# A change to a kernel

A Trainium2 kernel in raw Bass. Each change is traced through the code before it is run; then its result is given, and at the end why.

## The inputs

From the reference program:

~~~python
kernel_name = 'mk_xattn_ffn_d1_seqx_r8_256f14'
~~~

The reference program's inputs, by name, type and shape:

~~~text
x: float32 [8, 128, 256]
ctx_2048: float32 [8, 128, 256]
mask_BxS2_bk0: bool [8, 128]
L0_ffn_wa: float32 [256, 16]
L0_ffn_rg: float32 [16, 256, 128]
L0_ffn_rgb: float32 [16, 128]
L0_ffn_rw1: float32 [16, 256, 128]
L0_ffn_rb1: float32 [16, 128]
L0_ffn_rw2: float32 [16, 128, 256]
L0_ffn_rb2: float32 [16, 256]
L0_ffn_sg: float32 [2, 256, 128]
L0_ffn_sgb: float32 [2, 128]
L0_ffn_sw1: float32 [2, 256, 128]
L0_ffn_sb1: float32 [2, 128]
L0_ffn_sw2: float32 [2, 128, 256]
L0_ffn_sb2: float32 [2, 256]
~~~

## The kernel

This version passes the check below. Parts that the changes do not touch are left out, as marked.

~~~python
from contextlib import ExitStack
import concourse.bass as bass
from concourse import mybir
P = 128
F32 = mybir.dt.float32
U8 = mybir.dt.uint8
I32 = mybir.dt.int32
U32 = mybir.dt.uint32
BF16 = mybir.dt.bfloat16
ALU = mybir.AluOpType
ACT = mybir.ActivationFunctionType
AX = mybir.AxisListType
PE = mybir.EngineType.PE
DVE = mybir.EngineType.DVE
EPS = 1e-5
NEG = -1e30
def xattn_moe(nc, x, ctx_mem, mask, wa, rg, rgb, rw1, rb1, rw2, rb2, sg, sgb, sw1, sb1, sw2, sb2, out):
    T, S, D = x.shape
    E, _, F = rg.shape
    SH = sg.shape[0]
    EA = E + SH
    KC = D // P
    HALF = T * P // 2
    SCALE = float(D) ** -0.5
    GROUPS = ((0, 2), (2, 5), (5, T))
    ROUTED_TOGETHER = ((0, 4), (4, 6), (6, T))
    K = 2
    RANKS_READ = 10
    CONSTS = 6
    ROUTED_LOADS = 5 * E // 4 + 2
    XM_BANK = (0, 1, 7, 6)
    PROBS_BANK = (0, 1, 7)
    PROBS_COPIED_BY = ((0, 2, 4, 5, 6, 7), (1, 3))
    GATE_BANK = ((5, 1), (0, 2))
    UP_BANK = ((6, 3), (5, 1))
    DOWN_BANK = (2, 3, 4, 7)
    TURNED_BANK = (4, 7)
    HN_BANK = (0, 1, 7)
    NT = K * T + E - 1
    TILE_NOS = -(-NT // 4) * 4
    RING = 4
    LAST_LAG = 3
    PEELED = 7
    SLOT_RING = 6
    UNROLL = 12
    TURNS = (NT - PEELED) // UNROLL
    assert NT == PEELED + UNROLL * TURNS and UNROLL % RING == 0 and UNROLL % SLOT_RING == 0
    assert S == P and F == P and D == 2 * P and SH == 2 and E % 2 == 0
    stack = ExitStack()
    with stack:
        def sb(name, shape, dt=F32):
            return stack.enter_context(nc.sbuf_tensor(name, shape, dt))
        def sem(name):
            return stack.enter_context(nc.semaphore(name))
        bank = [stack.enter_context(nc.psum_tensor(f"bank{i}", [P, 512], F32)) for i in range(8)]
        ident = sb("ident", [P, P])
        power = sb("power", [P, T])
        ones_row = sb("ones_row", [1, P], BF16)
        zeros = sb("zeros", [P, P])
        expert_no = sb("expert_no", [P, T, E])
        xs = sb("xs", [P, T, D])
        mem = sb("mem", [P, T, D])
        mask_row = sb("mask_row", [1, T * P], U8)
        wa_sb = sb("wa_sb", [P, KC, E])
        bias_rows = sb("bias_rows", [2 * EA, F])
        b2_rows = sb("b2_rows", [EA, D])
        shut_row = sb("shut_row", [1, T * P], BF16)
        stats = sb("stats", [P, T, 6])
        mean_var = sb("mean_var", [P, T, 2])
        var_eps = sb("var_eps", [P, T])
        exp_scale = sb("exp_scale", [P, T])
        neg_scale = sb("neg_scale", [P, T])
        rows = sb("rows", [P, K, T, D + 2])
        share = rows[:, :, :, D + 1:D + 2]
        hn = rows[:, 0, :, 0:D]
        rows_dest = rows[:, :, :, :].bitcast(U32)[:, :, :, D:D + 1]
        xc = rows[:, 1, :, 0:D]
        xm_t = sb("xm_t", [P, T, 4, P])
        row_max = sb("row_max", [P, T])
        neg_max = sb("neg_max", [P, T])
        probs = sb("probs", [P, T, P])
        prob_sum = sb("prob_sum", [P, T])
        prob_inv = sb("prob_inv", [P, T])
        prob_scale = sb("prob_scale", [P, T])
        probs_t = sb("probs_t", [P, T, P])
        acc = sb("acc", [P, T, D])
        stats2 = sb("stats2", [P, T, 6])
        mean_var2 = sb("mean_var2", [P, T, 2])
        var_eps2 = sb("var_eps2", [P, T])
        rstd2 = sb("rstd2", [P, T])
        shift2 = sb("shift2", [P, T])
# ... lines 92 to 106 left out
        before = sb("before", [P, P], BF16)
# ... lines 108 to 124 left out
        w_d = sb("w_d", [P, E, D])
        bias_gu = sb("bias_gu", [P, E, 2 * F])
        slots_in = sb("slots_in", [P, SLOT_RING, D + 2])
        slots_t = sb("slots_t", [P, 2, KC, P])
# ... lines 129 to 134 left out
        slots_dram = nc.dram_tensor("slots_dram", [NT * P, D + 2], F32).ap()
        results_dram = nc.dram_tensor("results_dram", [K * T * P, D], F32).ap()
# ... lines 137 to 149 left out
        w_in = [sem("w_in0"), sem("w_in1")]
        out_done = sem("out_done")
        shut_made = sem("shut_made")
        stat_made = sem("stat_made")
        aggr_made = sem("aggr_made")
        xc_made = sem("xc_made")
        scale1_made = sem("scale1_made")
        scale1_negated = sem("scale1_negated")
        sum_bounded = sem("sum_bounded")
        xm_turned = sem("xm_turned")
        xm_copied = sem("xm_copied")
        scores_made = sem("scores_made")
        max_made = sem("max_made")
        neg_made = sem("neg_made")
        probs_made = sem("probs_made")
        probs_turned = sem("probs_turned")
        probs_copied = [sem("probs_copied_by_act"), sem("probs_copied_by_dve")]
        inv_made = sem("inv_made")
        scale_made = sem("scale_made")
        read_made = sem("read_made")
        h_made = sem("h_made")
        stat2_made = sem("stat2_made")
        aggr2_made = sem("aggr2_made")
        rstd2_made = sem("rstd2_made")
        shift2_made = sem("shift2_made")
        hn_made = [sem("hn_made_even"), sem("hn_made_odd")]
        hn_turned = sem("hn_turned")
        hn_copied = sem("hn_copied")
        logits_made = sem("logits_made")
        best_made = sem("best_made")
        best_no_made = sem("best_no_made")
        route = sem("route")
        gate_exp = sem("gate_exp")
        combine_made = sem("combine_made")
        combine_turned = sem("combine_turned")
        combine_copied = sem("combine_copied")
        bias_turned = sem("bias_turned")
        bias_copied = sem("bias_copied")
        hn_added = sem("hn_added")
        empty_made = sem("empty_made")
        dest_copied = sem("dest_copied")
        pool_waited = sem("pool_waited")
        rows_made = sem("rows_made")
        share_made = sem("share_made")
        slots_cleared = sem("slots_cleared")
        routed_in = sem("routed_in")
        taken_made = sem("taken_made")
        ranks_made = sem("ranks_made")
        slot_made = sem("slot_made")
        tile_expert_made = sem("tile_expert_made")
        slots_sent = sem("slots_sent")
        slots_read = [sem(f"slots_read{j}") for j in range(SLOT_RING)]
        slots_turned = sem("slots_turned")
        slots_copied = sem("slots_copied")
        r_up_made = sem("r_up_made")
        r_biased = sem("r_biased")
        r_gelu_made = sem("r_gelu_made")
        r_y_made = sem("r_y_made")
        r_y_turned = sem("r_y_turned")
        r_y_copied = sem("r_y_copied")
        r_down_made = sem("r_down_made")
        r_out_copied = sem("r_out_copied")
        r_out_sent = [sem(f"r_out_sent{j}") for j in range(RING)]
        picked_in = [[sem(f"picked_in{t}_{k}") for k in range(K)] for t in range(0, T, 2)]
        picked_added = sem("picked_added")
        gate_made = sem("gate_made")
        up_made = sem("up_made")
        gelu_made = sem("gelu_made")
        y_made = sem("y_made")
        first_down_made = sem("first_down_made")
        shared_made = sem("shared_made")
        down_added = sem("down_added")
        block = stack.enter_context(nc.Block())
        def experts_of(engine, n, a, b):
            a, b = a // 4 * 4, -(-b // 4) * 4
            _, values = nc.values_load_multi_w_load_instructions(
                tile_expert[0:1, bass.ds(UNROLL * n + a, b - a)], engines=(engine,), min_val=0, max_val=E - 1,
                skip_runtime_bounds_check_because="tile_expert is a minimum with E - 1 of counts")
            return dict(zip(range(a, b), values))
        def logits_bank(t):
            return bank[2 + [a <= t < b for a, b in ROUTED_TOGETHER].index(True)]
        @block.sync
        def _(sp):
            for g, (a, b) in enumerate(GROUPS):
                sp.dma_start(xs[:, a:b, :], x[a:b].rearrange("t p d -> p t d")).then_inc(x_in[g], 16)
                sp.dma_start(mem[:, a:b, :], ctx_mem[a:b].rearrange("t p d -> p t d")).then_inc(mem_in[g], 16)
                if g == 0:
                    sp.dma_start(mask_row[:, :], mask.rearrange("(o t) m -> o (t m)", o=1)).then_inc(mask_in, 16)
            sp.dma_start(wa_sb[:, :, :], wa.rearrange("(c p) e -> p c e", p=P)).then_inc(small_in, 16)
            for row, src in ((0, rgb), (E, sgb), (EA, rb1), (EA + E, sb1)):
                sp.dma_start(bias_rows[row:row + src.shape[0], :], src).then_inc(small_in, 16)
            sp.dma_start(b2_rows[0:E, :], rb2).then_inc(small_in, 16)
            sp.dma_start(b2_rows[E:EA, :], sb2).then_inc(small_in, 16)
            def load_expert(j, g, w1, w2):
                sp.dma_start(wg[:, j, :, :], g.rearrange("o (c p) f -> p (o c) f", p=P)).then_inc(w_in[j], 16)
                sp.dma_start(wu[:, j, :, :], w1.rearrange("o (c p) f -> p (o c) f", p=P)).then_inc(w_in[j], 16)
                sp.dma_start(wd[:, j, :], w2.rearrange("o f d -> f (o d)")).then_inc(w_in[j], 16)
            for j in range(SH):
                load_expert(j, sg[j:j + 1], sw1[j:j + 1], sw2[j:j + 1])
            sp.wait_ge(empty_made, 3)
            sp.dma_start(slots_dram.rearrange("(i p) d -> p i d", p=P),
                         empty[:, :].rearrange("p (o d) -> p o d", o=1).broadcast_to([P, NT, D + 2])
                         ).then_inc(slots_cleared, 16)
            for e in range(0, E, 4):
                for c in range(KC):
                    sp.dma_start(w_gu[:, c, e:e + 4, 0:F],
                                 rg[e:e + 4, c * P:(c + 1) * P, :].rearrange("e p f -> p e f")).then_inc(routed_in, 16)
                    sp.dma_start(w_gu[:, c, e:e + 4, F:2 * F],
                                 rw1[e:e + 4, c * P:(c + 1) * P, :].rearrange("e p f -> p e f")).then_inc(routed_in, 16)
                sp.dma_start(w_d[:, e:e + 4, :], rw2[e:e + 4].rearrange("e f d -> f e d")).then_inc(routed_in, 16)
            for half, src in enumerate((rgb, rb1)):
                sp.dma_start(bias_gu[:, :, half * F:(half + 1) * F],
                             src.rearrange("(o e) f -> o e f", o=1).broadcast_to([P, E, F])).then_inc(routed_in, 16)
            def read_slots(n, c):
                t = UNROLL * n + c
                sp.dma_start(slots_in[:, c % SLOT_RING, :],
                             slots_dram[bass.ds(t * P, P), :]).then_inc(slots_read[c % SLOT_RING], 16)
            sp.wait_ge(slots_sent, 16 * K * T)
            for c in range(SLOT_RING):
                read_slots(0, c)
            turns, rest = divmod(NT - SLOT_RING, UNROLL)
            with sp.Fori(0, turns) as n:
                for c in range(SLOT_RING, SLOT_RING + UNROLL):
                    sp.wait_ge(r_y_made, UNROLL * n + c - SLOT_RING + 1)
                    sp.wait_ge(dest_copied, UNROLL * n + c - SLOT_RING + 1)
                    read_slots(n, c)
            for c in range(NT - rest, NT):
                sp.wait_ge(r_y_made, c - SLOT_RING + 1)
                sp.wait_ge(dest_copied, c - SLOT_RING + 1)
                read_slots(0, c)
            for j in range(RING):
                sp.wait_ge(r_out_sent[j], 16 * len(range(j, NT, RING)))
            for t in range(0, T, 2):
                for k in range(K):
                    sp.dma_start(picked[:, k, t:t + 2, :],
                                 results_dram[(k * T + t) * P:(k * T + t + 2) * P, :].rearrange("(t p) d -> p t d", p=P)
                                 ).then_inc(picked_in[t // 2][k], 16)
            for t in range(0, T, 2):
                sp.wait_ge(picked_added, K * (t + 2))
                sp.dma_start(out[t:t + 2].rearrange("t p d -> p t d"), acc[:, t:t + 2, :]).then_inc(out_done, 16)
            sp.wait_ge(out_done, 16 * T // 2)
        @block.gpsimd
        def _(pool):
            pool.memset(ident[:, :], 0.0).then_inc(ident_made, 1)
            pool.wait_ge(ident_made, 1)
            pool.affine_select(out=ident[:, :], in_=ident[:, :], compare_op=ALU.not_equal, fill=1.0, base=0,
                               pattern=[[-1, P]], channel_multiplier=1).then_inc(ident_made, 1)
            pool.memset(power[:, :], -0.5).then_inc(power_made, 1)
            pool.memset(ones_row[:, :], 1.0).then_inc(ones_made, 1)
            pool.memset(empty[:, 0:D], 0.0).then_inc(empty_made, 1)
            pool.memset(empty[:, :].bitcast(U32)[:, D:D + 1], K * T * P).then_inc(empty_made, 1)
            pool.memset(empty[:, D + 1:D + 2], 0.0).then_inc(empty_made, 1)
            pool.wait_ge(power_made, 1)
            def inverse_deviation(mv, ve, rs, mv_sem, ve_sem, rs_sem, a, b, by):
                pool.wait_ge(mv_sem, b)
                pool.tensor_scalar(ve[:, a:b], mv[:, a:b, 1], EPS, by, ALU.add, ALU.mult).then_inc(ve_sem, 1)
                pool.wait_ge(ve_sem, b // 2)
                pool.tensor_tensor(rs[:, a:b], ve[:, a:b], power[:, a:b], ALU.pow).then_inc(rs_sem, 1)
            for t in range(0, T, 2):
                inverse_deviation(mean_var, var_eps, exp_scale, aggr_made, eps_made, scale1_made, t, t + 2, float(D))
                pool.wait_ge(scale1_made, t // 2 + 1)
                pool.tensor_scalar(neg_scale[:, t:t + 2], exp_scale[:, t:t + 2], -1.0, None,
                                   ALU.mult).then_inc(scale1_negated, 1)
            pool.iota(expert_no[:, :, :], pattern=[[0, T], [1, E]], base=0, channel_multiplier=0,
                      allow_small_or_imprecise_dtypes=True).then_inc(consts, 1)
            pool.memset(combine[:, :, E:EA], 1.0).then_inc(consts, 1)
            pool.memset(ones[:, :], 1.0).then_inc(consts, 1)
            pool.wait_ge(consts, 3)
            pool.affine_select(out=before[:, :], in_=ones[:, :], compare_op=ALU.is_gt, fill=0.0, base=0,
                               pattern=[[1, P]], channel_multiplier=-1).then_inc(consts, 1)
            pool.iota(fill_mark[:, :, :], pattern=[[0, E], [P, T]], base=0, channel_multiplier=0,
                      allow_small_or_imprecise_dtypes=True).then_inc(consts, 1)
            pool.iota(tile_no[:, :, :], pattern=[[1, TILE_NOS], [0, E]], base=0, channel_multiplier=0,
                      allow_small_or_imprecise_dtypes=True).then_inc(consts, 1)
            pool.iota(rows_dest, pattern=[[P, K * T]], base=0, channel_multiplier=1).then_inc(rows_made, 1)
            for t in range(0, T, 2):
                inverse_deviation(mean_var2, var_eps2, rstd2, aggr2_made, eps2_made, rstd2_made, t, t + 2, 1.0)
            for t in range(T):
                pool.wait_ge(hn_made[t % 2], t // 2 + 1)
                pool.tensor_tensor(acc[:, t, :], acc[:, t, :], hn[:, t, :], ALU.add).then_inc(hn_added, 1)
            pool.wait_ge(slots_cleared, 16)
            pool.wait_ge(rows_made, 1 + T)
            pool.wait_ge(share_made, K)
            pool.wait_ge(slot_made, 1)
            for t in range(T):
                for k in range(K):
                    pool.indirect_dma_start(
                        out=slots_dram[:, :], out_offset=bass.IndirectOffsetOnAxis(ap=slot[:, k, t:t + 1], axis=0),
                        in_=rows[:, k, t, :], in_offset=None).then_inc(slots_sent, 16)
            def copy_dest(n, c):
                t = UNROLL * n + c
                pool.wait_ge(slots_read[c % SLOT_RING], 16 * (n * (UNROLL // SLOT_RING) + c // SLOT_RING + 1))
                if not isinstance(t, int) or t >= RING:
                    pool.wait_ge(r_out_sent[c % RING], 16 * (n * (UNROLL // RING) + c // RING))
                pool.sem_inc(pool_waited, 1)
                pool.tensor_copy(dest[:, c % RING:c % RING + 1],
                                 slots_in[:, c % SLOT_RING, :].bitcast(U32)[:, D:D + 1]).then_inc(dest_copied, 1)
            def send_results(n, c):
                t = UNROLL * n + c
                pool.wait_ge(dest_copied, t + 1)
                pool.wait_ge(r_out_copied, t + 1)
                pool.sem_inc(pool_waited, 1)
                pool.indirect_dma_start(
                    out=results_dram[:, :],
                    out_offset=bass.IndirectOffsetOnAxis(ap=dest[:, c % RING:c % RING + 1], axis=0),
                    in_=r_out[:, c % RING, :], in_offset=None, bounds_check=K * T * P - 1, oob_is_err=False
                ).then_inc(r_out_sent[c % RING], 16)
            def step(n, c):
                s = c if isinstance(n, int) else None
                if s is None or 1 <= s < NT + 1:
                    copy_dest(n, c - 1)
                if s is None or s >= LAST_LAG:
                    send_results(n, c - LAST_LAG)
            for c in range(PEELED):
                step(0, c)
            with pool.Fori(0, TURNS) as n:
                for c in range(PEELED, PEELED + UNROLL):
                    step(n, c)
            for c in range(NT, NT + LAST_LAG):
                step(0, c)
        @block.tensor
        def _(pe):
            def turn_inputs(t):
                for g, (a, _) in enumerate(GROUPS):
                    if t == a:
                        pe.wait_ge(mem_in[g], 16)
                if t >= 4:
                    pe.wait_ge(xm_copied, t - 3)
                for c in range(KC):
                    pe.transpose(bank[XM_BANK[t % 4]][:, (KC + c) * P:(KC + c + 1) * P], mem[:, t, c * P:(c + 1) * P],
                                 ident[:, :])
                pe.wait_ge(xc_made, t + 1)
                for c in range(KC):
                    mm = pe.transpose(bank[XM_BANK[t % 4]][:, c * P:(c + 1) * P], xc[:, t, c * P:(c + 1) * P],
                                      ident[:, :])
                mm.then_inc(xm_turned, 1)
            def score(t):
                pe.wait_ge(xm_copied, t + 1)
                if t >= 4:
                    pe.wait_ge(probs_made, t - 3)
                for c in range(KC):
                    pe.matmul(bank[2 + t % 4][:, 0:P], xm_t[:, t, c, :], xm_t[:, t, KC + c, :],
                              start=(c == 0), stop=False)
                pe.matmul(bank[2 + t % 4][:, 0:P], ones_row[:, :], shut_row[:, t * P:(t + 1) * P],
                          start=False, stop=True).then_inc(scores_made, 1)
            def wait_for_probs(t):
                by_dve = t in PROBS_COPIED_BY[1]
                pe.wait_ge(probs_copied[by_dve], PROBS_COPIED_BY[by_dve].index(t) + 1)
            def turn_probs(t):
                pe.wait_ge(probs_made, t + 1)
                if t >= 3:
                    wait_for_probs(t - 3)
                else:
                    pe.wait_ge(xm_copied, T - 3 + t)
                pe.transpose(bank[PROBS_BANK[t % 3]][:, 0:P], probs[:, t, :], ident[:, :]).then_inc(probs_turned, 1)
            def stay_warm(b, products):
                for i in range(products):
                    pe.matmul(bank[b][:, 0:P], zeros[:, :], zeros[:, :], start=True, stop=True)
            pe.wait_ge(zeros_made, 1)
            stay_warm(6, 8)
            pe.wait_ge(ident_made, 2)
            turn_inputs(0)
            turn_inputs(1)
            pe.wait_ge(ones_made, 1)
            pe.wait_ge(shut_made, 1)
            score(0)
            score(1)
            turn_inputs(2)
            turn_inputs(3)
            for t in range(2, T):
                if t + 2 < T:
                    turn_inputs(t + 2)
                score(t)
                if t >= T - 3:
                    turn_probs(t - (T - 3))
            def read_out(t):
                wait_for_probs(t)
                if t >= 4:
                    pe.wait_ge(h_made, t - 3)
                else:
                    pe.wait_ge(probs_made, t + 5)
                pe.matmul(bank[2 + t % 4][:, 0:D], probs_t[:, t, :], mem[:, t, :],
                          start=True, stop=True).then_inc(read_made, 1)
            for t in range(T):
                if t + 3 < T:
                    turn_probs(t + 3)
                if t == 4:
                    stay_warm(6, 3)
                read_out(t)
            pe.wait_ge(small_in, 7 * 16)
            pe.transpose(bank[6][:, 0:2 * EA], bias_rows[:, :], ident[0:2 * EA, 0:2 * EA]).then_inc(bias_turned, 1)
            stay_warm(7, 8)
            def turn_hn(t):
                pe.wait_ge(hn_made[t % 2], t // 2 + 1)
                if t >= 3:
                    pe.wait_ge(hn_copied, t - 2)
                for c in range(KC):
                    mm = pe.transpose(bank[HN_BANK[t % 3]][:, c * P:(c + 1) * P], hn[:, t, c * P:(c + 1) * P],
                                      ident[:, :])
                mm.then_inc(hn_turned, 1)
            def logits(t):
                pe.wait_ge(hn_copied, t + 1)
                for g, (a, _) in enumerate(ROUTED_TOGETHER):
                    if t == a:
                        pe.wait_ge(h_made, T - 3 + g)
                for c in range(KC):
                    mm = pe.matmul(logits_bank(t)[:, t * E:(t + 1) * E], hn_t[:, c, t * P:(t + 1) * P], wa_sb[:, c, :],
                                   start=(c == 0), stop=(c == KC - 1))
                mm.then_inc(logits_made, 1)
            def turn_combine():
                pe.wait_ge(combine_made, 1)
                for t in range(T):
                    mm = pe.transpose(bank[TURNED_BANK[t // 4]][0:EA, (t % 4) * P:(t % 4 + 1) * P], combine[:, t, :],
                                      ident[:, :])
                mm.then_inc(combine_turned, 1)
            def ranks():
                pe.wait_ge(consts, CONSTS)
                pe.wait_ge(taken_made, 1)
                pe.matmul(bank[7][:, 0:T * E], before[:, :], taken[:, :, :], start=True, stop=False,
                          skip_group_check=True)
                for t in range(T):
                    mm = pe.matmul(bank[7][:, (t + 1) * E:(T + 1) * E], ones[:, :],
                                   taken[:, t:t + 1, :].broadcast_to([P, T - t, E]),
                                   start=False, stop=(t == T - 1), skip_group_check=True)
                mm.then_inc(ranks_made, 1)
            def shared_gate(e, h, c):
                mm = pe.matmul(bank[GATE_BANK[e][h]][:, :], wg[:, e, c, :], hn_t[:, c, h * HALF:(h + 1) * HALF],
                               start=(c == 0), stop=(c == KC - 1))
                if c == KC - 1:
                    mm.then_inc(gate_made, 1)
            def shared_up(e, h):
                if e:
                    pe.wait_ge(gelu_made, h + 1)
                for c in range(KC):
                    mm = pe.matmul(bank[UP_BANK[e][h]][:, :], wu[:, e, c, :], hn_t[:, c, h * HALF:(h + 1) * HALF],
                                   start=(c == 0), stop=(c == KC - 1))
                mm.then_inc(up_made, 1)
            def down_place(t):
                return bank[DOWN_BANK[t // 2]][:, (t % 2) * D:(t % 2 + 1) * D]
            def shared_down(e):
                for t in range(T):
                    q, r = t // (T // 2), t % (T // 2)
                    if r == 0:
                        pe.wait_ge(y_made, 2 * e + q + 1)
                        if e == 0:
                            if q == 0:
                                pe.wait_ge(y_made, 2)
                                pe.wait_ge(gelu_made, 2 * SH)
                            else:
                                pe.wait_ge(combine_copied, 2)
                    mm = pe.matmul(down_place(t), y_t[:, q, r * P:(r + 1) * P], wd[:, e, :],
                                   start=(e == 0 and t % 2 == 0), stop=False, skip_group_check=True)
                    if t % 2 and e == 0:
                        mm.then_inc(first_down_made, 1)
            def shared_biases():
                for t in range(T):
                    mm = pe.matmul(down_place(t), combine_t[:, t * P:(t + 1) * P], b2_rows[:, :],
                                   start=False, stop=True, skip_group_check=True)
                    if t % 2:
                        mm.then_inc(shared_made, 1)
            def gate_part(i):
                t, c = divmod(i, KC)
                mm = pe.matmul(bank[GATE_BANK[0][0]][:, t * P:(t + 1) * P], wg[:, 0, c, :],
                               hn_t[:, c, t * P:(t + 1) * P], start=(c == 0), stop=(c == KC - 1))
                if i == KC * T // 2 - 1:
                    mm.then_inc(gate_made, 1)
            turn_hn(0)
            turn_hn(1)
            stay_warm(HN_BANK[2], 3)
            pe.wait_ge(w_in[0], 48)
            for t in range(2, T, 2):
                logits(t - 2)
                turn_hn(t)
                if t == 2:
                    pe.wait_ge(h_made, T)
                gate_part(t - 2)
                if t < T - 2:
                    logits(t - 1)
                turn_hn(t + 1)
                gate_part(t - 1)
            logits(T - 3)
            logits(T - 2)
            logits(T - 1)
            for i in range(T - 2, KC * T // 2):
                gate_part(i)
            shared_gate(0, 1, 0)
            ranks()
            shared_gate(0, 1, 1)
            pe.wait_ge(bias_copied, 1)
            shared_up(0, 0)
            shared_up(0, 1)
            pe.wait_ge(w_in[1], 48)
            for h in range(2):
                for c in range(KC):
                    shared_gate(1, h, c)
            shared_up(1, 0)
            shared_up(1, 1)
            pe.wait_ge(best_no_made, T)
            pe.wait_ge(route, RANKS_READ)
            turn_combine()
            shared_down(0)
            shared_down(1)
            shared_biases()
            stay_warm(5, 2)
            def turn_slots(n, c):
                t = UNROLL * n + c
                pe.wait_ge(slots_read[c % SLOT_RING], 16 * (n * (UNROLL // SLOT_RING) + c // SLOT_RING + 1))
                if isinstance(t, int) and t < 2:
                    pe.wait_ge(y_made, 2 * SH)
                else:
                    pe.wait_ge(slots_copied, t - 1)
                for k in range(KC):
                    mm = pe.transpose(bank[c % 2][:, k * P:(k + 1) * P], slots_in[:, c % SLOT_RING, k * P:(k + 1) * P],
                                      ident[:, :])
                mm.then_inc(slots_turned, 1)
            def routed_up(n, c, e):
                t = UNROLL * n + c
                pe.wait_ge(slots_copied, t + 1)
                if isinstance(t, int) and t < 2:
                    pe.wait_ge(down_added, T)
                else:
                    pe.wait_ge(r_biased, t - 1)
                for k in range(KC):
                    mm = pe.matmul(bank[2 + c % 2][:, 0:2 * F], slots_t[:, c % 2, k, :],
                                   w_gu[:, k, bass.ds(e, 1), :], start=(k == 0), stop=(k == KC - 1))
                mm.then_inc(r_up_made, 1)
            def routed_down(n, c, e):
                t = UNROLL * n + c
                pe.wait_ge(r_y_copied, t + 1)
                if isinstance(t, int) and t < 2:
                    pe.wait_ge(down_added, T)
                else:
                    pe.wait_ge(r_out_copied, t - 1)
                pe.matmul(bank[6 + c % 2][:, 0:D], r_yt[:, c % 2, :], w_d[:, bass.ds(e, 1), :],
                          start=True, stop=True).then_inc(r_down_made, 1)
            def turn_y(n, c):
                t = UNROLL * n + c
                pe.wait_ge(r_y_made, t + 1)
                if isinstance(t, int) and t < 2:
                    pe.wait_ge(down_added, T)
                else:
                    pe.wait_ge(r_y_copied, t - 1)
                pe.transpose(bank[4 + c % 2][:, 0:P], r_y[:, c % 2, :], ident[:, :]).then_inc(r_y_turned, 1)
            def step(n, c, expert, load=None):
                s = c if isinstance(n, int) else None
                if s is None or s < NT:
                    turn_slots(n, c)
                if load is not None:
                    expert.update(experts_of(PE, n, *load))
                if s is None or 1 <= s < NT + 1:
                    routed_up(n, c - 1, expert[c - 1])
                if s is None or s >= LAST_LAG:
                    routed_down(n, c - LAST_LAG, expert[c - LAST_LAG])
                if s is None or 2 <= s < NT + 2:
                    turn_y(n, c - 2)
            pe.wait_ge(tile_expert_made, 1)
            pe.wait_ge(routed_in, 16 * ROUTED_LOADS)
            expert = experts_of(PE, 0, 0, PEELED - 1)
            for c in range(PEELED):
                step(0, c, expert)
            with pe.Fori(0, TURNS) as n:
                expert = {}
                for c in range(PEELED, PEELED + UNROLL):
                    step(n, c, expert, (PEELED - LAST_LAG, PEELED + UNROLL - 1) if c == PEELED else None)
            expert = experts_of(PE, 0, NT - LAST_LAG, NT)
            for c in range(NT, NT + LAST_LAG):
                step(0, c, expert)
        def each_tile(step, first=0, last=T):
            for t in range(first, last):
                step(t, t % 2)
        @block.scalar
        def _(act):
            def copy_inputs(t):
                act.wait_ge(xm_turned, t + 1)
                act.copy(xm_t[:, t, :, :], bank[XM_BANK[t % 4]][:, :]).then_inc(xm_copied, 1)
            def exp_scores(t):
                act.wait_ge(neg_made, t + 1)
                act.activation(probs[:, t, :], bank[2 + t % 4][:, 0:P], ACT.Exp,
                               bias=neg_max[:, t:t + 1], scale=exp_scale[:, t:t + 1],
                               accum_out=prob_sum[:, t:t + 1]).then_inc(probs_made, 1)
            def copy_probs(t):
                act.wait_ge(probs_turned, t + 1)
                act.copy(probs_t[:, t, :], bank[PROBS_BANK[t % 3]][:, 0:P]).then_inc(probs_copied[0], 1)
# ... lines 633 to 643 left out
            def normalise(t):
                act.wait_ge(shift2_made, t // 2 + 1)
                act.activation(hn[:, t, :], acc[:, t, :], ACT.Identity, bias=shift2[:, t:t + 1],
                               scale=rstd2[:, t:t + 1]).then_inc(hn_made[0], 1)
            def copy_hn(t):
                act.wait_ge(hn_turned, t + 1)
                act.copy(hn_t[:, :, t * P:(t + 1) * P],
                         bank[HN_BANK[t % 3]][:, 0:D].rearrange("p (c s) -> p c s", c=KC)).then_inc(hn_copied, 1)
            def copy_row(t):
                act.copy(rows[:, 1, t, 0:D], hn[:, t, :]).then_inc(rows_made, 1)
            for t in range(T + 1):
                if t % 2 == 0 and t < T:
# ... lines 656 to 674 left out
            def copy_slots(n, c):
                t = UNROLL * n + c
                act.wait_ge(slots_turned, t + 1)
                if not isinstance(t, int) or t >= 2:
                    act.wait_ge(r_up_made, t - 1)
                act.copy(slots_t[:, c % 2, :, :], bank[c % 2][:, 0:D]).then_inc(slots_copied, 1)
            def routed_gelu(n, c):
                t = UNROLL * n + c
                act.wait_ge(r_biased, t + 1)
                if not isinstance(t, int) or t >= 2:
                    act.wait_ge(r_y_made, t - 1)
                act.activation(r_gated[:, c % 2, :], biased[:, c % 2, 0:F], ACT.Gelu).then_inc(r_gelu_made, 1)
            def copy_out(n, c):
                t = UNROLL * n + c
                act.wait_ge(r_down_made, t + 1)
                if not isinstance(t, int) or t >= RING:
                    act.wait_ge(r_out_sent[c % RING], 16 * (n * (UNROLL // RING) + c // RING))
                act.copy(r_out[:, c % RING, :], bank[6 + c % 2][:, 0:D]).then_inc(r_out_copied, 1)
            def step(n, c):
                s = c if isinstance(n, int) else None
                if s is None or s < NT:
                    copy_slots(n, c)
                if s is None or 1 <= s < NT + 1:
                    routed_gelu(n, c - 1)
                if s is None or s >= LAST_LAG:
                    copy_out(n, c - LAST_LAG)
            for c in range(PEELED):
# ... lines 702 to 708 left out
        def _(dve):
            def in_turns(steps, a, b):
                for i in range(a, b + len(steps) - 1):
                    for lag, step in enumerate(steps):
                        if a <= i - lag < b:
                            step(i - lag)
            def moments(src, st, st_sem):
                def step(t):
                    dve.bn_stats(st[:, t, :], src[:, t, :]).then_inc(st_sem, 1)
                return step
            def mean_and_var(st, mv, st_sem, mv_sem):
                def step(t):
                    dve.wait_ge(st_sem, t + 1)
                    dve.bn_aggr(mv[:, t, :], st[:, t, :]).then_inc(mv_sem, 1)
                return step
            def center(t):
                dve.wait_ge(aggr_made, t + 1)
                dve.tensor_scalar(xc[:, t, :], xs[:, t, :], mean_var[:, t, 0:1], None,
                                  ALU.subtract).then_inc(xc_made, 1)
            def first_norm(g):
                dve.wait_ge(x_in[g], 16)
                in_turns([moments(xs, stats, stat_made), mean_and_var(stats, mean_var, stat_made, aggr_made),
                          center], *GROUPS[g])
# ... lines 732 to 736 left out
            def maximum(t):
                dve.wait_ge(scores_made, t + 1)
                dve.tensor_reduce(row_max[:, t:t + 1], bank[2 + t % 4][:, 0:P], AX.X, ALU.max).then_inc(max_made, 1)
            def negated(t):
                dve.wait_ge(max_made, t + 1)
                dve.wait_ge(scale1_negated, t // 2 + 1)
                dve.scalar_tensor_tensor(out=neg_max[:, t:t + 1], in0=row_max[:, t:t + 1], scalar=NEG,
                                         in1=neg_scale[:, t:t + 1], op0=ALU.max, op1=ALU.mult).then_inc(neg_made, 1)
            def copy_probs(t):
                dve.wait_ge(probs_turned, t + 1)
                dve.tensor_copy(probs_t[:, t, :], bank[PROBS_BANK[t % 3]][:, 0:P]).then_inc(probs_copied[1], 1)
# ... lines 748 to 752 left out
            in_turns([maximum, negated], T - 1, T)
            def half(v, g):
                return v[:, g * T // 2:(g + 1) * T // 2]
            def bound_sums(g):
                dve.wait_ge(probs_made, (g + 1) * T // 2)
                dve.tensor_scalar(half(prob_sum, g), half(prob_sum, g), 0.5, None, ALU.max).then_inc(sum_bounded, 1)
            def invert_sums(g):
                dve.wait_ge(sum_bounded, g + 1)
                dve.reciprocal(half(prob_inv, g), half(prob_sum, g)).then_inc(inv_made, 1)
            def readout_factors(g):
                dve.wait_ge(inv_made, g + 1)
                dve.scalar_tensor_tensor(out=half(prob_scale, g), in0=half(row_max, g), scalar=NEG,
                                         in1=half(prob_inv, g), op0=ALU.is_gt, op1=ALU.mult).then_inc(scale_made, 1)
            bound_sums(0)
            invert_sums(0)
            copy_probs(3)
            readout_factors(0)
            def second_half(t):
                if t == 1:
                    bound_sums(1)
                elif t == 2:
                    invert_sums(1)
                elif t == 3:
                    readout_factors(1)
            def add_readout(t):
                dve.wait_ge(read_made, t + 1)
                dve.wait_ge(scale_made, 2 * t // T + 1)
                dve.scalar_tensor_tensor(out=acc[:, t, :], in0=bank[2 + t % 4][:, 0:D],
                                         scalar=prob_scale[:, t:t + 1], in1=xs[:, t, :],
                                         op0=ALU.mult, op1=ALU.add).then_inc(h_made, 1)
            def moments2(t):
                dve.wait_ge(h_made, t + 1)
                moments(acc, stats2, stat2_made)(t)
            def nothing(t):
                pass
            def normalise(t):
                if t % 2 == 0:
                    dve.wait_ge(rstd2_made, t // 2 + 1)
                    dve.scalar_tensor_tensor(out=shift2[:, t:t + 1], in0=mean_var2[:, t, 0:1], scalar=-1.0,
                                             in1=rstd2[:, t:t + 1], op0=ALU.mult, op1=ALU.mult).then_inc(shift2_made, 1)
                else:
                    dve.wait_ge(rstd2_made, t // 2 + 1)
                    dve.tensor_scalar(hn[:, t, :], acc[:, t, :], mean_var2[:, t, 0:1], rstd2[:, t:t + 1],
                                      ALU.subtract, ALU.mult).then_inc(hn_made[1], 1)
            in_turns([second_half, add_readout, moments2, mean_and_var(stats2, mean_var2, stat2_made, aggr2_made),
                      nothing, normalise], 0, T)
            def largest(t):
                for a, b in ROUTED_TOGETHER:
                    if t == a:
                        dve.wait_ge(logits_made, b)
                dve.max(best[:, t, :], logits_bank(t)[:, t * E:(t + 1) * E]).then_inc(best_made, 1)
            def largest_index(t):
                dve.wait_ge(best_made, t + 1)
                dve.max_index(best_no[:, t, :], best[:, t, :], logits_bank(t)[:, t * E:(t + 1) * E]).then_inc(best_no_made, 1)
            in_turns([largest, largest_index], 0, T)
            step = [0]
            def routed(ins):
                step[0] += 1
                ins.then_inc(route, 1)
                return step[0]
            dve.wait_ge(consts, CONSTS)
            dve.wait_ge(best_no_made, T)
            for k in range(K):
                both_chosen = routed(dve.tensor_tensor(chosen[:, k, :, :], expert_no[:, :, :],
                                                       best_no[:, :, k:k + 1].broadcast_to([P, T, E]), ALU.is_equal))
            dve.wait_ge(route, both_chosen)
            dve.tensor_tensor(taken[:, :, :], chosen[:, 0, :, :], chosen[:, 1, :, :], ALU.add).then_inc(taken_made, 1)
            dve.wait_ge(gate_exp, 1)
            plus_one = routed(dve.tensor_scalar(one_plus[:, :, :], exp_neg[:, :, :], 1.0, None, ALU.add))
            dve.wait_ge(route, plus_one)
            sigmoid = routed(dve.reciprocal(exp_neg[:, :, :], one_plus[:, :, :]))
            dve.wait_ge(ranks_made, 1)
            counts = bank[7][:, T * E:(T + 1) * E]
            filled = routed(dve.tensor_tensor(fills[:, :, :],
                                              counts.rearrange("p (e o) -> p e o", o=1).broadcast_to([P, E, T]),
                                              fill_mark[:, :, :], ALU.is_gt))
            dve.wait_ge(route, sigmoid)
# ... lines 830 to 836 left out
            ranked = routed(dve.scalar_tensor_tensor(out=rank_from_end[:, :, :],
                                                     in0=tiles[:, :].rearrange("p (o e) -> p o e", o=1).broadcast_to([P, T, E]),
                                                     scalar=-float(P), in1=bank[7][:, 0:T * E].rearrange("p (t e) -> p t e", t=T),
                                                     op0=ALU.mult, op1=ALU.add))
# ... lines 841 to 846 left out
            placed = routed(dve.scalar_tensor_tensor(out=slot_of[:, :, :],
                                                     in0=end[:, :].rearrange("p (o e) -> p o e", o=1).broadcast_to([P, T, E]),
                                                     scalar=float(P), in1=rank_from_end[:, :, :],
                                                     op0=ALU.mult, op1=ALU.add))
            dve.wait_ge(route, placed)
            parted = routed(dve.tensor_tensor(slot_part[:, :, :, :].rearrange("p k t e -> p k (t e)"),
                                              chosen[:, :, :, :].rearrange("p k t e -> p k (t e)"),
                                              slot_of[:, :, :].rearrange("p (o t) e -> p o (t e)", o=1).broadcast_to([P, K, T * E]),
                                              ALU.mult))
            dve.wait_ge(route, parted)
            with nc.allow_low_precision(reason="whole numbers below 2 ** 24"):
                dve.tensor_reduce(slot[:, :, :], slot_part[:, :, :, :], AX.X, ALU.add).then_inc(slot_made, 1)
            passed = routed(dve.tensor_tensor(past[:, :, :],
                                              end[0:1, :].rearrange("p (o e) -> p o e", o=1).broadcast_to([1, TILE_NOS, E]),
                                              tile_no[:, :, :], ALU.is_le))
            dve.wait_ge(share_made, K)
            for k in range(K):
                parts_made = routed(dve.tensor_tensor(part[:, k, :, :], chosen[:, k, :, :],
                                                      share[:, k, :, :].broadcast_to([P, T, E]), ALU.mult))
            dve.wait_ge(route, passed)
            found = routed(dve.tensor_reduce(tile_expert_f[:, :], past[:, :, :], AX.X, ALU.add))
# ... lines 868 to 870 left out
            dve.wait_ge(route, found)
            dve.tensor_scalar(tile_expert[:, :], tile_expert_f[:, :], float(E - 1), None,
                              ALU.min).then_inc(tile_expert_made, 1)
            for e in range(SH):
# ... lines 875 to 887 left out
            def add_bias(n, c, e):
                t = UNROLL * n + c
                dve.wait_ge(r_up_made, t + 1)
                if not isinstance(t, int) or t >= 2:
                    dve.wait_ge(r_y_made, t - 1)
                dve.tensor_tensor(biased[:, c % 2, :], bank[2 + c % 2][:, 0:2 * F],
                                  bias_gu[:, bass.ds(e, 1), :].rearrange("p o f -> p (o f)"), ALU.add).then_inc(r_biased, 1)
            def multiply(n, c):
                t = UNROLL * n + c
                dve.wait_ge(r_biased, t + 1)
                dve.wait_ge(r_gelu_made, t + 1)
                if not isinstance(t, int) or t >= 2:
                    dve.wait_ge(r_y_turned, t - 1)
                dve.scalar_tensor_tensor(out=r_y[:, c % 2, :], in0=r_gated[:, c % 2, :],
                                         scalar=slots_in[:, c % SLOT_RING, D + 1:D + 2], in1=biased[:, c % 2, F:2 * F],
                                         op0=ALU.mult, op1=ALU.mult).then_inc(r_y_made, 1)
            def copy_y(n, c):
                t = UNROLL * n + c
                dve.wait_ge(r_y_turned, t + 1)
                if not isinstance(t, int) or t >= 2:
                    dve.wait_ge(r_down_made, t - 1)
                dve.tensor_copy(r_yt[:, c % 2, :], bank[4 + c % 2][:, 0:P]).then_inc(r_y_copied, 1)
            def step(n, c, expert):
                s = c if isinstance(n, int) else None
                if s is None or 1 <= s < NT + 1:
                    add_bias(n, c - 1, expert[c - 1])
                if s is None or 2 <= s < NT + 2:
                    copy_y(n, c - 2)
                if s is None or 1 <= s < NT + 1:
                    multiply(n, c - 1)
            dve.wait_ge(tile_expert_made, 1)
            dve.wait_ge(routed_in, 16 * ROUTED_LOADS)
            expert = experts_of(DVE, 0, 0, PEELED - 1)
            for c in range(PEELED):
# ... lines 922 to 938 left out
_INS = ["x", "ctx_2048", "mask_BxS2_bk0", "L0_ffn_wa", "L0_ffn_rg", "L0_ffn_rgb", "L0_ffn_rw1", "L0_ffn_rb1",
        "L0_ffn_rw2", "L0_ffn_rb2", "L0_ffn_sg", "L0_ffn_sgb", "L0_ffn_sw1", "L0_ffn_sb1", "L0_ffn_sw2",
        "L0_ffn_sb2"]
_OUTS = [((8, 128, 256), "float32")]
def kernel(**inputs):
# ... lines 944 to 949 left out
    for name in _INS:
        a = _np.ascontiguousarray(inputs[name])
        arrays[f"in_{name}_dram"] = a
        args.append(nc.dram_tensor(f"in_{name}_dram", a.shape, _mybir.dt.from_np(a.dtype), kind="ExternalInput").ap())
    for i, (shape, dtype) in enumerate(_OUTS):
        dt = _mybir.dt.from_np(_np.dtype(dtype))
        args.append(nc.dram_tensor(f"out_{i}_dram", shape, dt, kind="ExternalOutput").ap())
# ... lines 957 to 961 left out
~~~

## The check

Each version is built for the chip and then run in the instruction-level simulator with its race detector on. The run must end, and the outputs must be finite and agree with the reference within bounds. A version can fail by a data race, a semaphore race, a deadlock, NaN or inf, wrong values, a read of memory that it has not written, or a refusal by the build. The simulator fills memory that was never written with NaN and refuses most reads of bytes that still belong to an earlier tile.

## Change 1, to the kernel above

~~~diff
--- before.py
+++ after.py
@@ -27,7 +27,7 @@
     K = 2
     RANKS_READ = 10
     CONSTS = 6
-    ROUTED_LOADS = 5 * E // 4 + 2
+    ROUTED_LOADS = 5 * E // 4 + 4
     XM_BANK = (0, 1, 7, 6)
     PROBS_BANK = (0, 1, 7)
     PROBS_COPIED_BY = ((0, 2, 4, 5, 6, 7), (1, 3))
@@ -38,6 +38,7 @@
     HN_BANK = (0, 1, 7)
     NT = K * T + E - 1
     TILE_NOS = -(-NT // 4) * 4
+    SENT_TOGETHER = 4
     RING = 4
     LAST_LAG = 3
     PEELED = 7
@@ -197,7 +198,7 @@
         ranks_made = sem("ranks_made")
         slot_made = sem("slot_made")
         tile_expert_made = sem("tile_expert_made")
-        slots_sent = sem("slots_sent")
+        slots_sent = [sem(f"slots_sent{i}") for i in range(K * T // SENT_TOGETHER)]
         slots_read = [sem(f"slots_read{j}") for j in range(SLOT_RING)]
         slots_turned = sem("slots_turned")
         slots_copied = sem("slots_copied")
@@ -257,14 +258,18 @@
                     sp.dma_start(w_gu[:, c, e:e + 4, F:2 * F],
                                  rw1[e:e + 4, c * P:(c + 1) * P, :].rearrange("e p f -> p e f")).then_inc(routed_in, 16)
                 sp.dma_start(w_d[:, e:e + 4, :], rw2[e:e + 4].rearrange("e f d -> f e d")).then_inc(routed_in, 16)
-            for half, src in enumerate((rgb, rb1)):
-                sp.dma_start(bias_gu[:, :, half * F:(half + 1) * F],
-                             src.rearrange("(o e) f -> o e f", o=1).broadcast_to([P, E, F])).then_inc(routed_in, 16)
+            for e in range(0, E, E // 2):
+                for half, src in enumerate((rgb, rb1)):
+                    sp.wait_ge(slots_sent[max(0, e // (E // 2) * 2 + half - 1)], 16 * SENT_TOGETHER)
+                    sp.dma_start(bias_gu[:, e:e + E // 2, half * F:(half + 1) * F],
+                                 src[e:e + E // 2].rearrange("(o e) f -> o e f", o=1).broadcast_to([P, E // 2, F])
+                                 ).then_inc(routed_in, 16)
             def read_slots(n, c):
                 t = UNROLL * n + c
                 sp.dma_start(slots_in[:, c % SLOT_RING, :],
                              slots_dram[bass.ds(t * P, P), :]).then_inc(slots_read[c % SLOT_RING], 16)
-            sp.wait_ge(slots_sent, 16 * K * T)
+            for i in range(K * T // SENT_TOGETHER):
+                sp.wait_ge(slots_sent[i], 16 * SENT_TOGETHER)
             for c in range(SLOT_RING):
                 read_slots(0, c)
             turns, rest = divmod(NT - SLOT_RING, UNROLL)
@@ -335,7 +340,7 @@
                 for k in range(K):
                     pool.indirect_dma_start(
                         out=slots_dram[:, :], out_offset=bass.IndirectOffsetOnAxis(ap=slot[:, k, t:t + 1], axis=0),
-                        in_=rows[:, k, t, :], in_offset=None).then_inc(slots_sent, 16)
+                        in_=rows[:, k, t, :], in_offset=None).then_inc(slots_sent[(K * t + k) // SENT_TOGETHER], 16)
             def copy_dest(n, c):
                 t = UNROLL * n + c
                 pool.wait_ge(slots_read[c % SLOT_RING], 16 * (n * (UNROLL // SLOT_RING) + c // SLOT_RING + 1))
@@ -433,12 +438,10 @@
             for t in range(T):
                 if t + 3 < T:
                     turn_probs(t + 3)
-                if t == 4:
-                    stay_warm(6, 3)
                 read_out(t)
             pe.wait_ge(small_in, 7 * 16)
             pe.transpose(bank[6][:, 0:2 * EA], bias_rows[:, :], ident[0:2 * EA, 0:2 * EA]).then_inc(bias_turned, 1)
-            stay_warm(7, 8)
+            stay_warm(7, 4)
             def turn_hn(t):
                 pe.wait_ge(hn_made[t % 2], t // 2 + 1)
                 if t >= 3:
@@ -550,7 +553,7 @@
             shared_down(0)
             shared_down(1)
             shared_biases()
-            stay_warm(5, 2)
+            stay_warm(5, 5)
             def turn_slots(n, c):
                 t = UNROLL * n + c
                 pe.wait_ge(slots_read[c % SLOT_RING], 16 * (n * (UNROLL // SLOT_RING) + c // SLOT_RING + 1))
~~~

### Trace

1. The diff, hunk by hunk.
 - `ROUTED_LOADS` goes from `5 * E // 4 + 2` to `+ 4`; it is the target of the `routed_in` waits.
 - `SENT_TOGETHER = 4` is a new constant.
 - `slots_sent` becomes a list of `K * T // SENT_TOGETHER` semaphores.
 - The two `bias_gu` loads become four half loads, each behind a wait on a member of `slots_sent`.
 - The single wait for `16 * K * T` becomes a loop over the list.
 - The scatter's `then_inc` picks `slots_sent[(K * t + k) // SENT_TOGETHER]`.
 - `stay_warm(6, 3)` at `t == 4` is removed (bank 6).
 - `stay_warm(7, 8)` becomes `stay_warm(7, 4)` (bank 7).
 - `stay_warm(5, 2)` becomes `stay_warm(5, 5)` (bank 5).

2. Sizes. `_OUTS` gives T = 8, and K = 2. The assertion `NT == PEELED + UNROLL * TURNS` with NT = 15 + E requires E = 4, 16, 28 and so on. `bias_rows` has `2 * EA` partitions, and 2 * (16 + 2) = 36 fits. E is therefore a multiple of 4 in any case; E = 16 is used for the hand runs, giving NT = 31 and TURNS = 2.

3. Is the new load count right? Per group of four experts the loop issues 2 * KC + 1 = 5 loads, so E = 16 gives 20 = 5 * 16 // 4. The bias loop runs e = 0, 8 and half = 0, 1: four loads. The total is 24, and `ROUTED_LOADS` = 20 + 4 = 24. The semaphore ends at 384, and both PE and DVE wait for `16 * ROUTED_LOADS` = 384. Nothing less than the full total is used, so no early engine completions of one load can stand in for another. The printed waits agree with the count.

4. Do the list indices stay in range? The list has 16 // 4 = 4 members. Pool's loops run t outside and k inside: t = 0, k = 0 gives 0 // 4 = 0; t = 1, k = 1 gives 3 // 4 = 0; t = 2, k = 0 gives 1; t = 5, k = 1 gives 11 // 4 = 2; t = 7, k = 1 gives 15 // 4 = 3. Each member receives four scatters, hence 64. The waits ask for `16 * SENT_TOGETHER` = 64, exactly the total of each.

5. Could a wait at 64 be met with some scatter unfinished? The Trainium skill's DMA page warns that DMAs in flight sharing one semaphore can fill an intermediate count for each other. Here 64 needs every one of the sixteen increments of all four scatters, and nothing else increments that member. No intermediate value is waited on. The count is therefore a completion of the whole group.

6. Which members do the bias loads wait for? `max(0, e // (E // 2) * 2 + half - 1)`: e = 0, half 0 gives max(0, -1) = 0; e = 0, half 1 gives 0; e = 8, half 0 gives 2 + 0 - 1 = 1; e = 8, half 1 gives 2. All lie below 4, and each can reach 64.

7. Can SP now deadlock? SP holds at member 0 until Pool's first four scatters have completed. Pool needs `slots_cleared` 16, `rows_made` 1 + T, `share_made` K and `slot_made` 1. The clearing DMA is issued by SP before the routed loads. `slot_made` comes from DVE's routing, which depends on `logits_made`, `ranks_made`, `gate_exp` and constants.

 Those need `wa_sb`, `bias_rows`, x, mem and the shared weights in `w_in`, all issued by SP earlier. The `routed_in` waits that are printed stand on PE after `shared_biases()` and `stay_warm(5, 5)`, and on DVE after `tile_expert_made`; both come after the work that feeds `slot_made`. DVE's own `dve.wait_ge(share_made, K)` precedes its `routed_in` wait too. The writer of `share` is in left-out lines; no printed line ties it to `routed_in`.

 Pool's sixteen scatters carry no wait between them, so members 1, 2 and 3 follow. After the bias loads SP needs nothing before it issues `read_slots`. No cycle is found in the printed lines.

8. Are the four bias loads complete and legal? For e = 0 the destination is `bias_gu[:, 0:8, 0:128]` and then `[:, 0:8, 128:256]`; for e = 8 it is experts 8 to 15. The four boxes are disjoint and cover `[P, 16, 256]`. The source `src[e:e + 8]` of shape [8, F] becomes [1, 8, F] and is broadcast to [P, 8, F], matching the destination. A repeated source is allowed by the skill's DMA rules. The outer dimension is 128 partitions on both sides, and each row is 512 contiguous bytes. There is no cast, so the SP queue is legal.

9. Who reads `bias_gu`? `add_bias` on DVE reads one expert's row after `dve.wait_ge(routed_in, 16 * ROUTED_LOADS)`. This stands before the first printed step of that engine's routed loop, so the later arrival is covered by the same wait.

10. Does `read_slots` still follow every scatter? The loop waits for members 0 to 3 at 64 each on SP before `read_slots(0, c)`. All sixteen scatters are thereby covered, the same set as the former 256. The loads sit between, but on the same in-order sequencer. That reuse of DRAM rows closes.

11. Does dropping `stay_warm(6, 3)` remove a wait or an initial write? `stay_warm` contains only matmuls of `zeros`. Bank 6's next writer is the `bias_rows` transpose, which overwrites what it later reads. Earlier readers of bank 6 are the XM copies of t = 3 and 7, and PE has passed `xm_copied` 8 in `score(7)`. Nothing depended on the zeros.

12. Does `stay_warm(7, 4)` meet a reader? Bank 7 was last read by the copies of probabilities t = 2 and 5. `read_out` has called `wait_for_probs` through t = 7 before this point. Fewer products leave that order unchanged.

13. Does `stay_warm(5, 5)` overtake a reader of bank 5? Its last data are `UP_BANK[1][0]`, consumed on the way to `y_made`. `shared_down(1)` with q = 1 waits for `y_made` 2 + 1 + 1 = 4, the last of four products, before these matmuls. `DOWN_BANK` is (2, 3, 4, 7), so bank 5 holds no live sum. The next use is `turn_y` on PE itself, and the skill's PSUM page has matmul writes land in issue order. Three extra products change only time.

14. Is there room for three more semaphores? The printed list is on the order of a hundred against the 256 on the core, of which some are reserved. A use of `slots_sent` in the left-out lines is not visible; the printed uses are all converted.

15. Weighing. No fault was found. The riskiest new access is SP holding the bias loads behind the scatters; it closes because the scatters' printed waits need only loads issued earlier and `routed_in` is awaited only at its new total of 24 loads. The forecast is that this version should pass.

Verdict before the run: it passes the check (chance of passing: 93 in 100).

### Result

The version passed the check.

## Why change 1 passed

A near version failed with a semaphore race:

~~~text
SemaphoreRace: SP (I-95) waits for semaphore $168 slots_sent >= 16, which can be met by Pool (I-367) (incremented it to 16) and also by Pool (I-412) (incremented it to 256): on hardware the wait may pass after either.
~~~

From that version to this one:

~~~diff
--- before.py
+++ after.py
@@ -39,4 +39,5 @@
     NT = K * T + E - 1
     TILE_NOS = -(-NT // 4) * 4
+    SENT_TOGETHER = 4
     RING = 4
     LAST_LAG = 3
@@ -198,5 +199,5 @@
         slot_made = sem("slot_made")
         tile_expert_made = sem("tile_expert_made")
-        slots_sent = sem("slots_sent")
+        slots_sent = [sem(f"slots_sent{i}") for i in range(K * T // SENT_TOGETHER)]
         slots_read = [sem(f"slots_read{j}") for j in range(SLOT_RING)]
         slots_turned = sem("slots_turned")
@@ -260,5 +261,5 @@
             for e in range(0, E, E // 2):
                 for half, src in enumerate((rgb, rb1)):
-                    sp.wait_ge(slots_sent, 16 * (2 * (e // (E // 2)) + half + 1))
+                    sp.wait_ge(slots_sent[max(0, e // (E // 2) * 2 + half - 1)], 16 * SENT_TOGETHER)
                     sp.dma_start(bias_gu[:, e:e + E // 2, half * F:(half + 1) * F],
                                  src[e:e + E // 2].rearrange("(o e) f -> o e f", o=1).broadcast_to([P, E // 2, F])
@@ -268,5 +269,6 @@
                 sp.dma_start(slots_in[:, c % SLOT_RING, :],
                              slots_dram[bass.ds(t * P, P), :]).then_inc(slots_read[c % SLOT_RING], 16)
-            sp.wait_ge(slots_sent, 16 * K * T)
+            for i in range(K * T // SENT_TOGETHER):
+                sp.wait_ge(slots_sent[i], 16 * SENT_TOGETHER)
             for c in range(SLOT_RING):
                 read_slots(0, c)
@@ -339,5 +341,5 @@
                     pool.indirect_dma_start(
                         out=slots_dram[:, :], out_offset=bass.IndirectOffsetOnAxis(ap=slot[:, k, t:t + 1], axis=0),
-                        in_=rows[:, k, t, :], in_offset=None).then_inc(slots_sent, 16)
+                        in_=rows[:, k, t, :], in_offset=None).then_inc(slots_sent[(K * t + k) // SENT_TOGETHER], 16)
             def copy_dest(n, c):
                 t = UNROLL * n + c
~~~

The easiest place to break was the pacing of the `bias_gu` loads by the scatters. Four scatters share each member of `slots_sent`, and they may finish in any order.

The index `(K * t + k) // SENT_TOGETHER` gives each member four scatters, 64 in all, and every wait asks for `16 * SENT_TOGETHER`, which is 64. No partial count is waited on, so passing needs all four.

The near version kept one semaphore for all sixteen scatters and waited for 16, 32, 48 and 64 of 256. The message shows the first of these, `slots_sent >= 16`, which could be met by I-367 or by I-412, the latter having raised it to 256. They are likely two of the scatters, since the message names only Pool.

The deciding rule is in the message: increments that are ordered neither after the wait nor after one another may not be able to stand in for one another in meeting one wait. The Trainium skill's DMA page agrees that an intermediate count does not tell which transfer has landed.

The near version's early waits only delayed loads; `sp.wait_ge(slots_sent, 16 * K * T)` still stood before `read_slots`, so harm on a chip is doubtful and was not run.

The count 24 in `ROUTED_LOADS` (for E = 16) matches twenty weight loads and four bias loads, and SP's new waits depend on nothing it issues later in the printed lines.

The trace in hindsight. The forecast was right. Steps 4 and 5 decided it: indices 0 to 3, four scatters each, and 64 as the full total of a member. Steps 3, 6 and 10 also recount correctly: 24 loads, members 0, 0, 1 and 2, and all sixteen scatters awaited before `read_slots`.

One sentence of step 7 is false: after the bias loads SP still waits for all four members of `slots_sent` before `read_slots`, as step 10 says, and the bias loads had not waited for member 3. The conclusion stands, since Pool's scatters carry no wait between them.

Step 7 rested partly on the left-out writer of `share`, and step 14 on left-out uses of `slots_sent`; the pass settles both for the simulator. Step 2 picked E = 16 by choice among 4, 16 and 28, though the printed shape of `L0_ffn_wa` gives it; the load counts and the indices hold for each.

To carry over. When a single DMA semaphore is split so that part of a stream can be awaited, check that each wait equals the full total of its own semaphore, or that every increment it does not count is ordered after the wait or after the increments it counts; then check that the engine holding that wait has already issued everything the awaited transfers need.
